# A change to a kernel

A Trainium2 kernel in raw Bass. Each change is traced through the code before it is run; then its result is given, and at the end why.

## The inputs

From the reference program:

~~~python
kernel_name = 'mk_xattn_ffn_d2_seqx_r4_4503e3'
~~~

The reference program's inputs, by name, type and shape:

~~~text
x: float32 [2, 512, 512]
ctx_2048: float32 [2, 1024, 512]
L0_ffn_gate_w: float32 [8, 512]
L0_ffn_w1: float32 [8, 512, 1024]
L0_ffn_w2: float32 [8, 1024, 512]
L0_ffn_w3: float32 [8, 512, 1024]
L1_xattn_Wq: float32 [512, 512]
L1_xattn_bq: float32 [512]
L1_xattn_Wkv: float32 [512, 1024]
L1_xattn_bkv: float32 [1024]
L1_xattn_Wp: float32 [512, 512]
L1_xattn_bp: float32 [512]
L1_ffn_w_gate: float32 [2048, 512]
L1_ffn_w_up: float32 [2048, 512]
L1_ffn_w_down: float32 [512, 2048]
L1_ffn_ln_weight: float32 [2048]
~~~

## The kernel

This version passes the check below. Parts that the changes do not touch are left out, as marked.

~~~python
from contextlib import ExitStack
import concourse.bass as bass
from concourse import mybir
F32 = mybir.dt.float32
BF16 = mybir.dt.bfloat16
F16 = mybir.dt.float16
I16 = mybir.dt.int16
I32 = mybir.dt.int32
U8 = mybir.dt.uint8
ALU = mybir.AluOpType
ACT = mybir.ActivationFunctionType
X = mybir.AxisListType.X
BYTES = {F32: 4, I32: 4, BF16: 2, F16: 2, I16: 2, U8: 1}
P = 128
B, SQ, SK, D = 2, 512, 1024, 512
H, HD = 16, 32
T = B * SQ
NT = T // P
NC = B * SK // P
KC = D // P
E, EH = 8, 1024
EC = EH // P
SLOTS = 2 * T // P + E - 1
FI = 2048
FC = FI // P
UNITS = B * H
QT, KT = SQ // P, SK // P
# ... lines 28 to 31 left out
KBLK, QBLK = 4, 4
KROW = KBLK * HD
VROW = KROW + 2
QROW = QBLK * HD
K3 = 3 * HD
K2 = 2 * HD
MAGIC = 12582912.0
# ... lines 39 to 44 left out
LN_EPS, RMS_EPS = 1e-5, 1e-6
CONSTS = 13
LN_STEPS = 3 * NT + 6
# ... lines 48 to 52 left out
def at(u):
    return u + 1
def past(u, n):
    return not isinstance(u, int) or u >= n
def within(u, n):
    return not isinstance(u, int) or u < n
def sweep(eng, n, body):
    for u in range(2):
        body(u, u, 0, u == 0, u == n - 1)
    pairs = max((n - 3) // 2, 0)
    if pairs:
        with eng.Fori(1, pairs + 1) as i:
            body(2 * i, 0, i, False, False)
            body(2 * i + 1, 1, i, False, False)
    for u in range(2 + 2 * pairs, n):
        body(u, u % 2, u // 2, False, u == n - 1)
def sweep4(eng, n, body):
    for u in range(4):
        body(u, u, 0, u == 0, u == n - 1)
    with eng.Fori(1, n // 4 - 1) as i:
        for a in range(4):
            body(4 * i + a, a, i, False, False)
    for u in range(n - 4, n):
        body(u, u % 4, u // 4, False, u == n - 1)
# ... lines 77 to 84 left out
def program(nc, x, ctx_in, gate_w, w1, w2, w3, Wq, bq, Wkv, bkv, Wp, bp, w_gate, w_up, w_down, ln_w, out):
    with ExitStack() as stack:
        def sem(name):
            return stack.enter_context(nc.semaphore(name))
        ARENA = 207 * 1024
        arena = stack.enter_context(nc.sbuf_tensor("arena", [P, ARENA], U8))
        scores = stack.enter_context(nc.psum_tensor("scores", [P, 4 * 512], F32))
        bank4 = stack.enter_context(nc.psum_tensor("bank4", [P, 512], F32))
        bank5 = stack.enter_context(nc.psum_tensor("bank5", [P, 512], F32))
        bank6 = stack.enter_context(nc.psum_tensor("bank6", [P, 512], F32))
        bank7 = stack.enter_context(nc.psum_tensor("bank7", [P, 512], F32))
        class Region:
            def __init__(self, start, end=ARENA):
                self.at, self.end = start, end
            def take(self, dtype, *shape):
                n = BYTES[dtype]
                for s in shape:
                    n *= s
                view = arena[:, self.at:self.at + n].bitcast(dtype)
                self.at += (n + 31) // 32 * 32
                assert self.at <= self.end, "the region is full"
                names = "abcdef"[:len(shape)]
                if len(shape) > 1:
                    sizes = {names[i]: shape[i] for i in range(len(shape))}
                    view = view.rearrange(f"p ({' '.join(names)}) -> p {' '.join(names)}", **sizes)
                return view
        kst_d = nc.dram_tensor("kst_d", (H, K3, B * SK), BF16, kind="Internal").ap()
        qst_d = nc.dram_tensor("qst_d", (H, K3, T), BF16, kind="Internal").ap()
        xs_d = nc.dram_tensor("xs_d", (SLOTS * P, D), F32, kind="Internal").ap()
        tern_d = nc.dram_tensor("tern_d", (3, P, FI * D // P), BF16, kind="Internal").ap()
        v_d = nc.dram_tensor("v_d", (NC, P, D), F32, kind="Internal").ap()
# ... lines 116 to 121 stand in the diff
        idb = keep.take(BF16, P)
        mask_q = keep.take(BF16, P)
        mask_k = keep.take(BF16, P)
        tri = keep.take(BF16, P)
        ones = keep.take(BF16, P)
        iota_e = keep.take(F32, E)
        iota_s = keep.take(F32, SLOTS + 1)
        stats = keep.take(F32, NT, 6)
        mv = keep.take(F32, NT, 2)
        std0 = keep.take(F32, NT)
        ln_t = keep.take(F32, 6, NT)
        wsums = keep.take(F32, NC, 3)
# ... lines 134 to 168 stand in the diff
        kA = [ra.take(BF16, KT, P) for _ in range(4)]
        kC = [ra.take(BF16, KT, P) for _ in range(4)]
        qA = [ra.take(BF16, QT, P) for _ in range(4)]
# ... lines 172 to 179 stand in the diff
        mparts = ra.take(BF16, QT, 2)
        osum = ra.take(F32, QT, HD)
        rl = ra.take(F32, QT)
        rm = Region(base)
        wbuf = [(rm.take(F32, 2, KC, EH), rm.take(F32, EC, D)) for _ in range(2)]
# ... lines 185 to 257 left out
        def context_parts(u):
            rows = kvrow.rearrange("p b h t c -> p b h (t c)")
            view = rows[:, bass.ds(u // KT, 1), :, bass.ds((u % KT) * KROW, KBLK * HD)]
            return view.rearrange("p b h (c d) -> p (b h) c d", d=HD)
# ... lines 262 to 267 left out
        w_rows = [w_gate, w_up, w_down.rearrange("o (c n) -> (o c) n", n=D)]
        def by_head(row):
            return row.rearrange("p (h d) -> p h d", h=H)
        def each(col, shape):
            return col.rearrange("p (n o) -> p n o", o=1).broadcast_to([P] + shape)
        x_t = x.rearrange("b (t p) d -> p (b t) d", p=P)
# ... lines 274 to 281 stand in the diff
        smax_done, max_done, m_step = sem("smax_done"), sem("max_done"), sem("m_step")
        st_done, exp_done, p1_done, p2_done = (sem(n) for n in ("st_done", "exp_done", "p1_done", "p2_done"))
        pv_done, oread_done, o_done = (sem(n) for n in ("pv_done", "oread_done", "o_done"))
        att_added = sem("att_added")
        gw_loaded, xs_zeroed = sem("gw_loaded"), sem("xs_zeroed")
# ... lines 287 to 308 left out
        p_ready = sem("p_ready")
        pT_in = [sem(f"pT_in{i}") for i in range(PBUF)]
# ... lines 311 to 317 stand in the diff
        lnw_loaded = sem("lnw_loaded")
        wT_in, wdT_in, bp_added = (sem(n) for n in ("wT_in", "wdT_in", "bp_added"))
# ... lines 320 to 324 left out
        stored = sem("stored")
# ... lines 326 to 361 stand in the diff
                sp.dma_start_transpose(qA[a], qrow[:, b, h].rearrange("p t c -> p (t c)")).then_inc(kq_in[a], 16)
            def stage_copies(u):
                a, k = u % 4, u // 4
                b, h = divmod(u, H)
                sp.wait_ge(kq_in[a], 32 * (k + 1))
                sp.dma_start(kC[a][0:K2], kA[a][0:K2]).then_inc(kq_copied[a], 16)
                sp.dma_start(qC[a][0:K2], qA[a][HD:HD + K2]).then_inc(kq_copied[a], 16)
# ... lines 369 to 372 left out
            for u in range(UNITS):
# ... lines 374 to 379 stand in the diff
            with sp.register("expert") as expert:
                def load_slot(u, a, k, first, last):
                    sp.reg_load(expert, slot_e[0:1, bass.ds(u, 1)])
                    e = sp.snap(expert)
                    if past(u, 2):
                        sp.wait_ge(xs_turned, at(u - 2))
                    if not first:
                        sp.dma_start(xsin[a], xs_d[bass.ds(u * P, P), :]).then_inc(xs_loaded[a], 16)
# ... lines 388 to 434 left out
        def _(pool):
# ... lines 436 to 452 left out
            made(pool.iota(iota_e, pattern=[[1, E]], base=0, channel_multiplier=0, allow_small_or_imprecise_dtypes=True))
# ... lines 454 to 475 stand in the diff
                for j in range(2):
                    pool.indirect_dma_start(xs_d, bass.IndirectOffsetOnAxis(ap=posi[:, j, t:t + 1], axis=0), xn[:, t, :], None).then_inc(scattered, 16)
            pool.wait_ge(scattered, 16 * 2 * NT)
            pool.wait_ge(v_step, 3)
            for g in range(NC // 4):
                a, tiles = g % 2, slice(4 * g, 4 * g + 4)
                if g >= 2:
                    pool.wait_ge(v_made, 3 * (g - 1))
                pool.dma_start(vchunk[a], v_d[tiles].rearrange("t p d -> p t d")).then_inc(v_back, 16)
                pool.wait_ge(v_back, 16 * (g + 1))
                pool.tensor_tensor(vchunk[a], vchunk[a], vinv.rearrange("p (o d) -> p o d", o=1).broadcast_to([P, 4, D]), ALU.mult).then_inc(v_made, 1)
                pool.wait_ge(v_made, 3 * g + 1)
                pool.tensor_scalar(vchunk[a], vchunk[a], MAGIC, None, ALU.add).then_inc(v_made, 1)
                pool.wait_ge(v_made, 3 * g + 2)
                pool.tensor_scalar(vint[:, tiles], vchunk[a], MAGIC, None, ALU.subtract).then_inc(v_made, 1)
            pool.wait_ge(scattered, 16 * 2 * NT)
            pool.wait_ge(w_mean, 3)
# ... lines 493 to 544 left out
            for h in range(H):
                bias_head(h)
                if h == 0:
                    pool.wait_ge(wp_loaded, 32)
                    pool.wait_ge(ln_step, 3 * LN_STEPS)
                if h < NT:
                    pool.tensor_tensor(xres[:, h], xres[:, h], bp_row, ALU.add).then_inc(bp_added, 1)
# ... lines 552 to 554 left out
                pool.tensor_tensor(hball[:, t], hball[:, t], lnw, ALU.mult).then_inc(fy_done, 1)
# ... lines 556 to 601 stand in the diff
                    pe.wait_ge(kq_in[b], 32 * (k + 1))
                if past(u, 1) or t >= 2:
                    pe.wait_ge(max_done, QT * u + t - 1)
# ... lines 605 to 609 left out
                pe.matmul(scores[:, s + 512 + n - P:s + 512 + n], idb, mask_q, start=False, stop=True).then_inc(smax_done, 1)
            def turn_m(u, b):
                pe.wait_ge(m_step, 2 * u + 2)
                view = bank6[:].bitcast(BF16)
# ... lines 614 to 616 left out
            def st(u, a, k, first, r):
                if k == 0:
                    pe.wait_ge(kq_copied[a], 32 * (r + 1))
# ... lines 620 to 627 stand in the diff
                qa, qc = qA[a].rearrange("p t n -> p (t n)"), qC[a].rearrange("p t n -> p (t n)")
                pe.matmul(bank[:, 0:w], kA[a][:, k], qa[:, SQ - w:SQ], start=True, stop=False)
                ins = pe.matmul(bank[:, 0:w], kC[a][0:K2 + 2, k], qc[0:K2 + 2, SQ - w:SQ], start=False, stop=not diag)
# ... lines 631 to 743 left out
            def turn_q(u, a, first):
# ... lines 745 to 747 left out
                for g, bank in enumerate((bank4, bank5)):
                    view = bank[:].bitcast(BF16)
# ... lines 750 to 774 left out
            def a1_pv(h, a, t, first):
                i = t % PBUF
                bank = (bank6, bank7)[a]
# ... lines 778 to 806 left out
            def turn_o(t):
# ... lines 808 to 811 left out
                bank = (bank4, bank5)[t % 2]
# ... lines 813 to 829 left out
            def turn_x4(t):
# ... lines 831 to 837 left out
                view = x4_bank(t)[:].bitcast(BF16)
# ... lines 839 to 856 left out
            def turn_hidden(t):
# ... lines 858 to 860 left out
                for g in range(2):
                    if t:
                        pe.wait_ge(fhT_ready, 2 * (t - 1) + g + 1)
                    view = scores[:, 1024 + g * 512:1536 + g * 512].bitcast(BF16)
# ... lines 865 to 878 left out
            for t in range(NT):
                pe.wait_ge(fhT_ready, 2 * t + 2)
                bank = (bank6, bank7)[t % 2]
# ... lines 882 to 891 left out
        def _(act):
            act.dma_start(wkv, Wkv.rearrange("(k p) n -> p k n", p=P)).then_inc(wkv_loaded, 16)
            act.dma_start(bkv_row, bkv.partition_broadcast(P)).then_inc(wkv_loaded, 16)
            def copy_ctx(u, a):
# ... lines 896 to 951 stand in the diff
            def att_unit(u, a, k, first, last):
                b = (a + 1) % 4
                for g in range(4):
                    for j in (2 * g, 2 * g + 1):
# ... lines 956 to 958 left out
                        act.activation(eP[:, OFF[j]:OFF[j] + WID[j]], (bank4, bank5)[j % 2][:, 0:WID[j]], ACT.Exp, scale=SCALE).then_inc(exp_done, 1)
                    if not first:
                        act.wait_ge(pv_done, 4 * (u - 1) + g + 1)
                    if g == 3 and not last:
                        copy_m(u + 1, b)
# ... lines 964 to 970 stand in the diff
                for t in range(NT):
                    act.wait_ge(turned, at(t))
                    act.activation(dst[:, :, t * P:(t + 1) * P], banks[t % 2][:].rearrange("p (c n) -> p c n", c=KC), ACT.Copy).then_inc(ready, 1)
            std(2)
            copy_rows(XT, xn_turned, xT_ready, (bank4, bank5))
            act.wait_ge(r_step, 2)
            act.activation(r8[1], r8[0], ACT.Exp).then_inc(r_exp, 1)
# ... lines 978 to 1022 left out
            def half(g):
# ... lines 1024 to 1043 left out
            for t in range(NT):
                for q in range(4):
# ... lines 1046 to 1053 left out
                    act.activation(sgb[:, q * 512:(q + 1) * 512], scores[:, (q % 2) * 512:(q % 2) * 512 + 512], ACT.Silu, scale=gscale[:, 0, t:t + 1]).then_inc(fsilu_done, 1)
# ... lines 1055 to 1061 left out
            root(7, std0[:, half(1)], fsm[:, 0, half(1)])
            for t in range(len(HIDDEN_TURNS), NT):
# ... lines 1064 to 1123 stand in the diff
                            lambda: dve.tensor_tensor(tmp[:, 2], var, tmp[:, 1], ALU.mult),
                            lambda: dve.tensor_tensor(tmp[:, 3], tmp[:, 2], std, ALU.add),
                            lambda: dve.reciprocal(tmp[:, 4], tmp[:, 3]),
                            lambda: dve.tensor_scalar(tmp[:, 1], tmp[:, 4], 2.0, None, ALU.mult)):
                    ins().then_inc(step, 1)
                    n += 1
                    dve.wait_ge(step, n)
                return n
            def tile_stats(j, t):
                dve.bn_stats(stats[:, t], xres[:, t]).then_inc(ln_step, 1)
                dve.wait_ge(ln_step, LN_STEPS * j + 2 * t + 1)
                dve.bn_aggr(mv[:, t], stats[:, t]).then_inc(ln_step, 1)
            def layer_norm(j, dst):
                n = LN_STEPS * j + 2 * NT
                dve.wait_ge(ln_step, n)
                dve.tensor_scalar(ln_t[:, 0], mv[:, :, 1], LN_EPS, None, ALU.add).then_inc(ln_var, 1)
                dve.wait_ge(ln_var, j + 1)
                n = rsqrt(ln_t[:, 0], std0, ln_t, (ln_std, j + 1), ln_step, n)
                dve.scalar_tensor_tensor(ln_t[:, 5], mv[:, :, 0], -1.0, ln_t[:, 1], ALU.mult, ALU.mult).then_inc(ln_step, 1)
                n += 1
                dve.wait_ge(ln_step, n)
# ... lines 1145 to 1178 stand in the diff
                if t == 0 and past(u, 1):
                    dve.wait_ge(m_step, 2 * u)
                dve.reduce_max(mx[:, t:t + 1], scores[:, s:s + 512 + (t + 1) * P], X).then_inc(max_done, 1)
            def split_m(u, first):
                dve.wait_ge(max_done, QT * u + QT)
# ... lines 1184 to 1226 left out
            for t in range(NT):
                dve.tensor_tensor(by_head(xres[:, t]), by_head(xres[:, t]), oatt[:, t // QT, :, t % QT], ALU.add).then_inc(att_added, 1)
                dve.wait_ge(att_added, at(t))
                tile_stats(1, t)
# ... lines 1231 to 1236 stand in the diff
                ins.then_inc(r_step, 1)
                n += 1
# ... lines 1239 to 1276 left out
            r(dve.tensor_tensor(cmp, te[2].rearrange("p (o e) -> p o e", o=1).broadcast_to([P, SLOTS + 1, E]),
                                each(iota_s, [SLOTS + 1, E]), ALU.is_le))
            r(dve.tensor_reduce(slot_f, cmp, X, ALU.add))
            r(dve.tensor_scalar(slot_e, slot_f, float(E - 1), None, ALU.min))
            assert n == R_STEPS
            dve.wait_ge(all_reduced, 1)
            dve.tensor_scalar(svrow, svrow, 1.0 / 127.0, 1e-8, ALU.mult, ALU.max).then_inc(v_step, 1)
            dve.wait_ge(v_step, 2)
            dve.reciprocal(vinv, svrow).then_inc(v_step, 1)
            def copy_slot(u, a):
                dve.wait_ge(xs_turned, at(u))
                dve.tensor_copy(xsT[a].rearrange("p c n -> p (c n)"), bank6[:, :]).then_inc(xsT_ready, 1)
            def slot(u, a, k, first, last):
                for half in range(2):
                    if not first:
                        dve.wait_ge(h_turned, 2 * (u - 1) + half + 1)
                    dve.wait_ge(silu_done, 2 * u + half + 1)
                    dve.wait_ge(up_done, 4 * u + 2 * half + 2)
                    dve.tensor_tensor(hb[:, half * 512:half * 512 + 512], scores[:, 1024 + half * 512:1536 + half * 512],
                                      sg[:, half * 512:half * 512 + 512], ALU.mult).then_inc(h_done, 1)
# ... lines 1297 to 1334 left out
            def read_scores(h, a, t, first):
# ... lines 1336 to 1338 left out
                for half in range(2):
                    s = half * 1024
                    dve.wait_ge(s_done, 2 * n + half + 1)
                    dve.tensor_scalar(ssb[i][:, s:s + 1024], scores[:, s:s + 1024], nsq[:, bass.ds(h, 1), t], None, ALU.mult, ALU.min,
                                      accum_out=nmx[i][:, half:half + 1]).then_inc(s_read, 1)
            def finish_head(h, a):
                bank = (bank6, bank7)[a]
# ... lines 1346 to 1379 left out
            def half(g):
# ... lines 1381 to 1502 left out
~~~

## The check

Each version is built for the chip and then run in the instruction-level simulator with its race detector on. The run must end, and the outputs must be finite and agree with the reference within bounds. A version can fail by a data race, a semaphore race, a deadlock, NaN or inf, wrong values, a read of memory that it has not written, or a refusal by the build. The simulator fills memory that was never written with NaN and refuses most reads of bytes that still belong to an earlier tile.

## Change 1, to the kernel above

~~~diff
--- before.py
+++ after.py
@@ -116,6 +116,7 @@
         ys_d = nc.dram_tensor("ys_d", (SLOTS * P, D), F32, kind="Internal").ap()
         keep = Region(0)
         xres = keep.take(F32, NT, D)
+        vint_at = keep.at
         vint = keep.take(BF16, NC, D)
         svrow = keep.take(F32, D)
         idf = keep.take(F32, P)
@@ -134,35 +135,40 @@
         wst = keep.take(F32, 5, 3)
         base = keep.at
         consts_made = sem("consts_made")
-        x_loaded = [sem(f"x_loaded{b}") for b in range(B)]
+        x_loaded = [sem(f"x_loaded{j}") for j in range(2)]
         wkv_loaded = sem("wkv_loaded")
-        ctx_loaded = [sem(f"ctx_loaded{a}") for a in range(2)]
+        ctx_loaded = [sem(f"ctx_loaded{a}") for a in range(4)]
         ctx_turned, ctxT_ready = sem("ctx_turned"), sem("ctxT_ready")
         c1_done, cr_done, c2_done, c3_done = (sem(n) for n in ("c1_done", "cr_done", "c2_done", "c3_done"))
         k_proj, v_proj, kf_done, vf_done = (sem(n) for n in ("k_proj", "v_proj", "kf_done", "vf_done"))
         k_step, kd_done = sem("k_step"), sem("kd_done")
         kq_done, kqr_done, krow_ready = (sem(n) for n in ("kq_done", "kqr_done", "krow_ready"))
-        k_turned, kT_ready = sem("k_turned"), sem("kT_ready")
+        kT_in = [sem(f"kT_in{a}") for a in range(2)]
         kst_stored = [sem(f"kst_stored{a}") for a in range(2)]
         ones_set = sem("ones_set")
-        v_step, all_reduced, v_stored, v_back, v_made = (
-            sem(n) for n in ("v_step", "all_reduced", "v_stored", "v_back", "v_made"))
+        v_step, all_reduced, v_back, v_made = (sem(n) for n in ("v_step", "all_reduced", "v_back", "v_made"))
+        v_stored = [sem(f"v_stored{a}") for a in range(2)]
+        vam_step = sem("vam_step")
         rk = Region(base)
         kvrow = rk.take(BF16, B, H, KT, KROW)
         after_kvrow = rk.at
         wkv = rk.take(F32, KC, 2 * D)
+        krow = [rk.take(BF16, H, 3, HD) for _ in range(2)]
+        kTbuf = [rk.take(BF16, 3 * HD * H // P, P) for _ in range(2)]
         bkv_row = rk.take(F32, 2 * D)
-        cin = [rk.take(F32, D) for _ in range(2)]
+        cin = [rk.take(F32, D) for _ in range(4)]
         cT = [rk.take(F32, KC, P) for _ in range(2)]
         cr = rk.take(F32, D)
         kf, kx, kr, kd, kqr = (rk.take(F32, H, HD) for _ in range(5))
         kam, ks, kinv = (rk.take(F32, H) for _ in range(3))
-        krow = [rk.take(BF16, H, 3, HD) for _ in range(2)]
-        kTbuf = [rk.take(BF16, H, P) for _ in range(2)]
-        vf = rk.take(F32, NC, D)
         wpiece = [rk.take(F32, 3, D) for _ in range(2)]
-        zero = rk.take(F32, D)
-        vam = kf.rearrange("p a b -> p (a b)")
+        after_kv = rk.at
+        spare = Region(vint_at)
+        zero = spare.take(F32, D)
+        vam = spare.take(F32, D)
+        qr_late = spare.take(F32, QT, D)
+        vabs = spare.take(F32, D)
+        assert spare.at <= vint_at + 2 * NC * D
         ra = Region(after_kvrow)
         qrow = ra.take(BF16, B, H, QT, QROW)
         vst = [ra.take(BF16, KT, VROW) for _ in range(2)]
@@ -172,8 +178,10 @@
         qC = [ra.take(BF16, QT, P) for _ in range(4)]
         oatt = ra.take(F32, B, H, QT, HD)
         xn0 = oatt.rearrange("p b h t d -> p (b h t d)").rearrange("p (t d) -> p t d", t=NT)
-        qr = Region(ra.at).take(F32, NT, D)
+        qr = Region(ra.at).take(F32, QT, D)
         eP = ra.take(F32, NP)
+        assert ra.at >= after_kv
+        vf = Region(ra.at).take(F32, 2, D)
         p1 = ra.take(F16, NP)
         p2 = ra.take(F16, NP)
         mx = ra.take(F32, QT)
@@ -274,8 +282,7 @@
         out_t = out.rearrange("b (t p) d -> p (b t) d", p=P)
         ctx_t = ctx_in.rearrange("b (t p) d -> (b t) p d", p=P)
         ln_step, ln_var, ln_std = sem("ln_step"), sem("ln_var"), sem("ln_std")
-        qs12, qs_r, qs3 = (sem(n) for n in ("qs12", "qs_r", "qs3"))
-        qrow_ready = sem("qrow_ready")
+        qs_step = sem("qs_step")
         v_in = [sem(f"v_in{a}") for a in range(2)]
         kq_in, kq_copied = ([sem(f"{n}{a}") for a in range(4)] for n in ("kq_in", "kq_copied"))
         m_turned, m_ready = sem("m_turned"), sem("m_ready")
@@ -311,7 +318,7 @@
         av_done, a_post = sem("av_done"), sem("a_post")
         o_turned, oT_ready, o_proj, o_added = (sem(n) for n in ("o_turned", "oT_ready", "o_proj", "o_added"))
         wpiece_loaded = [sem(f"wpiece_loaded{a}") for a in range(2)]
-        wpiece_done, wsum_done, w_mean = (sem(n) for n in ("wpiece_done", "wsum_done", "w_mean"))
+        wpiece_done, w_mean = (sem(n) for n in ("wpiece_done", "w_mean"))
         w_in = [sem(f"w_in{a}") for a in range(2)]
         w_step, tern_made = sem("w_step"), sem("tern_made")
         tern_stored = [sem(f"tern_stored{a}") for a in range(2)]
@@ -326,36 +333,52 @@
         block = stack.enter_context(nc.Block())
         @block.sync
         def _(sp):
+            k_rows = kst_d.rearrange("h r n -> (h r) n").rearrange("(m p) n -> p m n", p=P)
+            def load_ctx(u):
+                if u >= 4:
+                    sp.wait_ge(ctx_turned, u - 3)
+                    sp.wait_ge(c1_done, u - 3)
+                    sp.wait_ge(cr_done, u - 3)
+                sp.dma_start(cin[u % 4], ctx_t[u]).then_inc(ctx_loaded[u % 4], 16)
+            def load_pieces(u):
+                if u >= 2:
+                    sp.wait_ge(wpiece_done, u - 1)
+                for w in range(3):
+                    sp.dma_start(wpiece[u % 2][:, w], w_rows[w][u * P:(u + 1) * P, :]).then_inc(wpiece_loaded[u % 2], 16)
+            def load_x(t):
+                if t >= 2:
+                    sp.wait_ge(ln_step, 2 * (t - 1))
+                sp.dma_start(xres[:, t], x_t[:, t]).then_inc(x_loaded[t % 2], 16)
             def store_v(u):
-                sp.wait_ge(vf_done, at(u))
-                sp.dma_start(v_d[bass.ds(u, 1)].rearrange("t p d -> p (t d)"), vf[:, bass.ds(u, 1)].rearrange("p u d -> p (u d)")).then_inc(v_stored, 16)
-            def load_ctx(u, a, k, first, last):
-                if past(u, 2):
-                    sp.wait_ge(ctx_turned, at(u - 2))
-                    sp.wait_ge(c1_done, at(u - 2))
-                    sp.wait_ge(cr_done, at(u - 2))
-                sp.dma_start(cin[a], ctx_t[bass.ds(u, 1)].rearrange("a p d -> p (a d)")).then_inc(ctx_loaded[a], 16)
-                if past(u, 2):
-                    sp.wait_ge(wpiece_done, at(u - 2))
-                for w in range(3):
-                    sp.dma_start(wpiece[a][:, w], w_rows[w][bass.ds(u * P, P), :]).then_inc(wpiece_loaded[a], 16)
-                if past(u, 2):
+                sp.wait_ge(vf_done, u + 1)
+                sp.dma_start(v_d[u], vf[:, u % 2]).then_inc(v_stored[u % 2], 16)
+            def turn_k(u):
+                sp.wait_ge(krow_ready, u + 1)
+                if u >= 2:
+                    sp.wait_ge(kst_stored[u % 2], 16 * (u // 2))
+                sp.dma_start_transpose(kTbuf[u % 2], krow[u % 2].rearrange("p h c d -> p (h c d)")).then_inc(kT_in[u % 2], 16)
+            for u in range(2):
+                load_ctx(u)
+            for u in range(NC):
+                if u + 2 < NC:
+                    load_ctx(u + 2)
+                if u % 2 == 0:
+                    load_x(u // 2)
+                load_pieces(u)
+                if u >= 2:
                     store_v(u - 2)
-            sweep(sp, NC, load_ctx)
-            for b in range(B):
-                sp.dma_start(xres[:, b * QT:(b + 1) * QT, :], x_t[:, b * QT:(b + 1) * QT, :]).then_inc(x_loaded[b], 16)
+                    turn_k(u - 2)
             for u in (NC - 2, NC - 1):
                 store_v(u)
+                turn_k(u)
             sp.wait_ge(consts_made, CONSTS + 1)
-            for s in range(SLOTS):
-                sp.dma_start(xs_d[s * P:(s + 1) * P, :], zero).then_inc(xs_zeroed, 16)
-            sp.wait_ge(qrow_ready, 1)
-            for a in range(2):
-                sp.wait_ge(kst_stored[a], 16 * (NC // 2))
-            sp.wait_ge(ones_set, 6)
             def stage_turned(u):
                 a, k = u % 4, u // 4
                 b, h = divmod(u, H)
+                if b == 0:
+                    sp.wait_ge(qs_step, 4 + 2 * (h // (H // 2)))
+                else:
+                    sp.wait_ge(ones_set, 11)
                 if u >= 4:
                     sp.wait_ge(st_done, KT * (u - 3))
                 sp.dma_start_transpose(kA[a], kvrow[:, b, h].rearrange("p t c -> p (t c)")).then_inc(kq_in[a], 16)
@@ -374,6 +397,10 @@
                 if u + 1 < UNITS:
                     stage_turned(u + 1)
                 stage_copies(u)
+                if 2 <= u < 2 + SLOTS:
+                    sp.dma_start(xs_d[(u - 2) * P:(u - 1) * P, :], zero).then_inc(xs_zeroed, 16)
+            for a in range(2):
+                sp.wait_ge(kst_stored[a], 16 * (NC // 2))
             sp.wait_ge(att_added, NT)
             sp.dma_start(gw[0:E, :], gate_w).then_inc(gw_loaded, 16)
             sp.wait_ge(r_step, R_STEPS)
@@ -454,22 +481,37 @@
             made(pool.iota(iota_s, pattern=[[1, SLOTS + 1]], base=0, channel_multiplier=0, allow_small_or_imprecise_dtypes=True))
             assert n == CONSTS
             pool.memset(zero, 0.0).then_inc(consts_made, 1)
-            def store_k(u, a, k, first, last):
-                pool.wait_ge(kT_ready, 2 * u + 2)
-                pool.dma_start(kst_d[:, :, bass.ds(u * P, P)].rearrange("h r n -> r h n"), kTbuf[a][0:K3]).then_inc(kst_stored[a], 16)
-            sweep(pool, NC, store_k)
-            pool.wait_ge(v_step, 1)
-            pool.partition_all_reduce(svrow, vam, P, bass.bass_isa.ReduceOp.absmax).then_inc(all_reduced, 1)
-            pool.wait_ge(all_reduced, 1)
-            pool.wait_ge(wsum_done, 1)
-            pool.partition_all_reduce(wst[:, 1], wst[:, 0], P, bass.bass_isa.ReduceOp.add).then_inc(all_reduced, 1)
-            pool.wait_ge(all_reduced, 2)
-            pool.wait_ge(qrow_ready, 1)
+            k_rows = kst_d.rearrange("h r n -> (h r) n").rearrange("(m p) n -> p m n", p=P)
+            for u in range(NC):
+                pool.wait_ge(kT_in[u % 2], 16 * (u // 2 + 1))
+                pool.dma_start(k_rows[:, :, u * P:(u + 1) * P], kTbuf[u % 2]).then_inc(kst_stored[u % 2], 16)
+            pool.wait_ge(consts_made, CONSTS + 1)
+            pool.wait_ge(ln_step, LN_STEPS)
             for a in range(4):
                 pool.memset(kC[a][K2:K2 + 2].rearrange("p t n -> p (t n)"), 1.0).then_inc(ones_set, 1)
                 pool.wait_ge(ones_set, a + 1)
             for a in range(2):
                 pool.memset(vst[a][:, :, KROW:VROW], 1.0).then_inc(ones_set, 1)
+                pool.wait_ge(ones_set, 5 + a)
+            for a in range(2):
+                pool.wait_ge(kst_stored[a], 16 * (NC // 2))
+            rows = xn0[:, QT:NT].rearrange("p t (h d) -> p t h d", h=H)
+            rest = qr_late.rearrange("p t (h d) -> p t h d", h=H)
+            parts = qrow[:, 1].rearrange("p h t (c d) -> p t h c d", d=HD)
+            pool.tensor_copy(parts[:, :, :, 1], rows).then_inc(ones_set, 1)
+            pool.wait_ge(ones_set, 7)
+            pool.tensor_copy(parts[:, :, :, 3], rows).then_inc(ones_set, 1)
+            pool.tensor_tensor(rest, rows, parts[:, :, :, 1], ALU.subtract).then_inc(ones_set, 1)
+            pool.wait_ge(ones_set, 9)
+            pool.tensor_copy(parts[:, :, :, 2], rest).then_inc(ones_set, 1)
+            pool.wait_ge(ones_set, 10)
+            pool.tensor_tensor(parts[:, :, :, 0], rest, parts[:, :, :, 2], ALU.subtract).then_inc(ones_set, 1)
+            pool.wait_ge(vam_step, NC + 1)
+            pool.partition_all_reduce(svrow, vam, P, bass.bass_isa.ReduceOp.absmax).then_inc(all_reduced, 1)
+            pool.wait_ge(all_reduced, 1)
+            pool.wait_ge(qs_step, 7)
+            pool.partition_all_reduce(wst[:, 1], wst[:, 0], P, bass.bass_isa.ReduceOp.add).then_inc(all_reduced, 1)
+            pool.wait_ge(all_reduced, 2)
             pool.wait_ge(r_step, R_STEPS)
             pool.wait_ge(xs_zeroed, 16 * SLOTS)
             for t in range(NT):
@@ -556,46 +598,33 @@
         @block.tensor
         def _(pe):
             pe.wait_ge(consts_made, CONSTS)
-            def turn_k(u, a):
-                pe.wait_ge(krow_ready, at(u))
-                if past(u, 1):
-                    pe.wait_ge(kT_ready, 2 * u)
-                for g, bank in enumerate((bank4, bank5)):
-                    view = bank[:].bitcast(BF16)
-                    for h in range(8):
-                        ins = pe.transpose(view[0:K3, h * P:(h + 1) * P],
-                                           krow[a][:, 8 * g + h].rearrange("p c d -> p (c d)"), idb)
-                    ins.then_inc(k_turned, 1)
             def turn_ctx(u, a, k):
                 pe.wait_ge(ctx_loaded[a], 16 * (k + 1))
-                if past(u, 1):
-                    pe.wait_ge(ctxT_ready, at(u - 1))
+                if past(u, 2):
+                    pe.wait_ge(ctxT_ready, at(u - 2))
                 for c in range(KC):
-                    ins = pe.transpose(bank6[:, c * P:(c + 1) * P], cin[a][:, c * P:(c + 1) * P], idf)
+                    ins = pe.transpose((bank6, bank4)[a % 2][:, c * P:(c + 1) * P], cin[a][:, c * P:(c + 1) * P], idf)
                 ins.then_inc(ctx_turned, 1)
             def kv_tile(u, a, k, first, last):
                 if first:
                     turn_ctx(0, 0, 0)
                 if not last:
-                    turn_ctx(u + 1, 1 - a, k + a)
+                    turn_ctx(u + 1, (a + 1) % 4, k + (a + 1) // 4)
                 pe.wait_ge(ctxT_ready, at(u))
                 if first:
                     pe.wait_ge(wkv_loaded, 32)
-                else:
-                    pe.wait_ge(kf_done, at(u - 1))
+                if past(u, 2):
+                    pe.wait_ge(kf_done, at(u - 2))
+                s = 1024 * (a % 2)
                 for c in range(KC):
-                    ins = pe.matmul(scores[:, 0:D], cT[a][:, c], wkv[:, c, 0:D], start=c == 0, stop=c == KC - 1)
+                    ins = pe.matmul(scores[:, s:s + D], cT[a % 2][:, c], wkv[:, c, 0:D], start=c == 0, stop=c == KC - 1)
                 ins.then_inc(k_proj, 1)
-                if not first:
-                    pe.wait_ge(vf_done, at(u - 1))
+                if past(u, 2):
+                    pe.wait_ge(vf_done, at(u - 2))
                 for c in range(KC):
-                    ins = pe.matmul(scores[:, D:2 * D], cT[a][:, c], wkv[:, c, D:2 * D], start=c == 0, stop=c == KC - 1)
+                    ins = pe.matmul(scores[:, s + D:s + 2 * D], cT[a % 2][:, c], wkv[:, c, D:2 * D], start=c == 0, stop=c == KC - 1)
                 ins.then_inc(v_proj, 1)
-                if not first:
-                    turn_k(u - 1, 1 - a)
-                if last:
-                    turn_k(u, a)
-            sweep(pe, NC, kv_tile)
+            sweep4(pe, NC, kv_tile)
             def smax(u, b, t, k):
                 s = 1024 * (t % 2)
                 if t == 0:
@@ -620,8 +649,8 @@
                     pe.wait_ge(m_ready, at(u))
                 if not (first and k < 2):
                     pe.wait_ge(exp_done, KT * u + k - 1)
-                else:
-                    pe.wait_ge(kT_ready, 2 * NC)
+                elif k == 0:
+                    pe.wait_ge(ones_set, 6)
                 bank = (bank4, bank5)[k % 2]
                 w = WID[k]
                 diag = k >= HALF
@@ -896,56 +925,66 @@
                 if past(u, 2):
                     act.wait_ge(v_proj, at(u - 2))
                 act.wait_ge(ctx_turned, at(u))
-                act.activation(cT[a].rearrange("p c n -> p (c n)"), bank6[:, :], ACT.Copy).then_inc(ctxT_ready, 1)
-            def first_part(u, a):
+                act.activation(cT[a % 2].rearrange("p c n -> p (c n)"), (bank6, bank4)[a % 2][:, :], ACT.Copy).then_inc(ctxT_ready, 1)
+            def first_part(u, a, j):
+                if past(u, 2):
+                    act.wait_ge(kT_in[a % 2], 16 * j)
                 act.wait_ge(kd_done, at(u))
-                act.activation(krow[a][:, :, 0], kd, ACT.Copy).then_inc(kq_done, 1)
+                act.activation(krow[a % 2][:, :, 0], kd, ACT.Copy).then_inc(kq_done, 1)
             def second_part(u, a):
                 act.wait_ge(kqr_done, at(u))
-                act.activation(krow[a][:, :, 1], kqr, ACT.Copy).then_inc(kq_done, 1)
+                act.activation(krow[a % 2][:, :, 1], kqr, ACT.Copy).then_inc(kq_done, 1)
+            def abs_v(u):
+                act.wait_ge(vf_done, u + 1)
+                act.wait_ge(vam_step, u + 1)
+                act.activation(vabs, vf[:, u % 2], ACT.Abs).then_inc(c2_done, 1)
             def kv_tile(u, a, k, first, last):
                 if first:
                     copy_ctx(0, 0)
                 if not last:
-                    copy_ctx(u + 1, 1 - a)
+                    copy_ctx(u + 1, (a + 1) % 4)
                 if not first:
-                    first_part(u - 1, 1 - a)
+                    first_part(u - 1, (a - 1) % 4, 2 * k + (a - 1) // 2)
                 act.wait_ge(ctx_loaded[a], 16 * (k + 1))
                 parts = context_parts(u)
                 act.activation(parts[:, :, 0:3:2], cin[a].rearrange("p (h o d) -> p h o d", h=H, o=1).broadcast_to([P, H, 2, HD]),
                                ACT.Copy).then_inc(c1_done, 1)
                 if not first:
-                    second_part(u - 1, 1 - a)
+                    second_part(u - 1, (a - 1) % 4)
                 act.wait_ge(cr_done, at(u))
                 act.activation(parts[:, :, 1], by_head(cr), ACT.Copy).then_inc(c2_done, 1)
+                if last:
+                    std(1)
                 if not first:
-                    copy_kT(u - 1, 1 - a, k - 1 + a)
+                    abs_v(u - 1)
+                act.wait_ge(wpiece_loaded[a % 2], 48 * (2 * k + a // 2 + 1))
+                for w in range(3):
+                    ins = act.activation(wpiece[a % 2][:, w], wpiece[a % 2][:, w], ACT.Abs, accum_out=wsums[:, u, w:w + 1])
+                ins.then_inc(wpiece_done, 1)
                 if last:
-                    first_part(u, a)
+                    first_part(u, a, 2 * k + a // 2)
                     second_part(u, a)
-                    copy_kT(u, a, k)
-            def copy_kT(u, a, k):
-                if past(u, 2):
-                    act.wait_ge(kst_stored[a], 16 * k)
-                for g, bank in enumerate((bank4, bank5)):
-                    act.wait_ge(k_turned, 2 * u + g + 1)
-                    act.activation(kTbuf[a][0:K3, 8 * g:8 * g + 8].rearrange("p h n -> p (h n)"),
-                                   bank[:].bitcast(BF16)[0:K3, :], ACT.Copy).then_inc(kT_ready, 1)
-            act.preload_act_table(ACT.Copy)
-            sweep(act, NC, kv_tile)
+                    abs_v(u)
             def std(n):
                 act.wait_ge(ln_var, n)
                 act.activation(std0, ln_t[:, 0], ACT.Sqrt).then_inc(ln_std, 1)
-            std(1)
-            act.wait_ge(all_reduced, 1)
-            for b in range(B):
-                act.wait_ge(ln_step, LN_STEPS - NT + (b + 1) * QT)
-                rows = xn0[:, b * QT:(b + 1) * QT].rearrange("p t (h d) -> p t h d", h=H)
-                parts = qrow[:, b].rearrange("p h t (c d) -> p t h c d", d=HD)
-                for blk in (1, 3):
-                    act.activation(parts[:, :, :, blk], rows, ACT.Copy).then_inc(qs12, 1)
-                act.wait_ge(qs_r, b + 1)
-                act.activation(parts[:, :, :, 2], qr[:, b * QT:(b + 1) * QT].rearrange("p t (h d) -> p t h d", h=H), ACT.Copy).then_inc(qs12, 1)
+            act.preload_act_table(ACT.Copy)
+            for u in range(NC):
+                kv_tile(u, u % 4, u // 4, u == 0, u == NC - 1)
+            act.preload_act_table(ACT.Exp)
+            rows = xn0[:, 0:QT].rearrange("p t (h d) -> p t h d", h=H)
+            parts = qrow[:, 0].rearrange("p h t (c d) -> p t h c d", d=HD)
+            rest = qr.rearrange("p t (h d) -> p t h d", h=H)
+            act.wait_ge(ln_step, LN_STEPS - NT + QT)
+            for g in range(2):
+                hs = slice(g * H // 2, (g + 1) * H // 2)
+                act.activation(parts[:, :, hs, 1], rows[:, :, hs], ACT.Copy).then_inc(kq_done, 1)
+            for g in range(2):
+                hs = slice(g * H // 2, (g + 1) * H // 2)
+                act.wait_ge(qs_step, g + 1)
+                act.activation(parts[:, :, hs, 2], rest[:, :, hs], ACT.Copy).then_inc(kq_done, 1)
+            for a in range(2):
+                act.wait_ge(v_stored[a], 16 * (NC // 2))
             def copy_m(u, b):
                 act.wait_ge(m_turned, at(u))
                 act.activation(qC[b][K2:K2 + 2].rearrange("p t n -> p (t n)"), bank6[:].bitcast(BF16)[K2:K2 + 2, 0:SQ], ACT.Copy).then_inc(m_ready, 1)
@@ -964,7 +1003,6 @@
                     act.wait_ge(exp_done, KT * u + 2 * g + 2)
                     s, e = OFF[2 * g], OFF[2 * g + 1] + WID[2 * g + 1]
                     act.activation(p1[:, s:e], eP[:, s:e], ACT.Copy).then_inc(p1_done, 1)
-            act.preload_act_table(ACT.Exp)
             copy_m(0, 0)
             sweep4(act, UNITS, att_unit)
             def copy_rows(dst, turned, ready, banks):
@@ -1064,60 +1102,6 @@
                 copy_hidden(t)
         @block.vector
         def _(dve):
-            def less_first_part(u, a):
-                dve.wait_ge(kq_done, 2 * u + 1)
-                dve.wait_ge(kd_done, at(u))
-                dve.tensor_tensor(kqr, kd, krow[a][:, :, 0], ALU.subtract).then_inc(kqr_done, 1)
-            def third_part(u, a):
-                dve.wait_ge(kq_done, 2 * u + 2)
-                dve.wait_ge(kqr_done, at(u))
-                dve.tensor_tensor(krow[a][:, :, 2], kqr, krow[a][:, :, 1], ALU.subtract).then_inc(krow_ready, 1)
-            def kv_tile(u, a, k, first, last):
-                parts = context_parts(u)
-                if not first:
-                    less_first_part(u - 1, 1 - a)
-                dve.wait_ge(c1_done, at(u))
-                if not first:
-                    dve.wait_ge(c3_done, at(u - 1))
-                dve.tensor_tensor(by_head(cr), by_head(cin[a]), parts[:, :, 0], ALU.subtract).then_inc(cr_done, 1)
-                dve.wait_ge(k_proj, at(u))
-                if first:
-                    dve.wait_ge(wkv_loaded, 32)
-                dve.tensor_tensor(kf.rearrange("p h d -> p (h d)"), scores[:, 0:D], bkv_row[:, 0:D], ALU.add).then_inc(kf_done, 1)
-                if not first:
-                    third_part(u - 1, 1 - a)
-                dve.wait_ge(kf_done, at(u))
-                dve.tensor_reduce(kam, kf, X, ALU.max, apply_absolute_value=True).then_inc(k_step, 1)
-                dve.wait_ge(k_step, 5 * u + 1)
-                dve.tensor_scalar(ks, kam, 1.0 / 127.0, 1e-8, ALU.mult, ALU.max).then_inc(k_step, 1)
-                dve.wait_ge(k_step, 5 * u + 2)
-                dve.reciprocal(kinv, ks).then_inc(k_step, 1)
-                dve.wait_ge(k_step, 5 * u + 3)
-                dve.tensor_tensor(kx, kf, each(kinv, [H, HD]), ALU.mult).then_inc(k_step, 1)
-                dve.wait_ge(k_step, 5 * u + 4)
-                dve.tensor_scalar(kr, kx, MAGIC, MAGIC, ALU.add, ALU.subtract).then_inc(k_step, 1)
-                dve.wait_ge(k_step, 5 * u + 5)
-                dve.tensor_tensor(kd, kr, each(ks, [H, HD]), ALU.mult).then_inc(kd_done, 1)
-                dve.wait_ge(v_proj, at(u))
-                dve.tensor_tensor(vf[:, bass.ds(u, 1)].rearrange("p u d -> p (u d)"), scores[:, D:2 * D], bkv_row[:, D:2 * D], ALU.add).then_inc(vf_done, 1)
-                dve.wait_ge(c2_done, at(u))
-                dve.tensor_tensor(parts[:, :, 3], by_head(cr), parts[:, :, 1], ALU.subtract).then_inc(c3_done, 1)
-                dve.wait_ge(wpiece_loaded[a], 48 * (k + 1))
-                dve.tensor_reduce(wsums[:, bass.ds(u, 1)].rearrange("p u w -> p (u w)"), wpiece[a], X, ALU.add,
-                                  apply_absolute_value=True).then_inc(wpiece_done, 1)
-                if last:
-                    less_first_part(u, a)
-                    third_part(u, a)
-            sweep(dve, NC, kv_tile)
-            dve.wait_ge(wpiece_done, NC)
-            dve.tensor_reduce(wst[:, 0], wsums.rearrange("p u w -> p w u"), X, ALU.add).then_inc(wsum_done, 1)
-            dve.wait_ge(vf_done, NC)
-            dve.tensor_reduce(vam, vf.rearrange("p t d -> p d t"), X, ALU.max, apply_absolute_value=True).then_inc(v_step, 1)
-            dve.wait_ge(all_reduced, 2)
-            dve.tensor_scalar(wst[:, 2], wst[:, 1], 1.0 / (FI * D), 1e-5, ALU.mult, ALU.max).then_inc(w_mean, 1)
-            dve.wait_ge(w_mean, 1)
-            for j, half in ((3, 0.5), (4, -0.5)):
-                dve.tensor_scalar(wst[:, j], wst[:, 2], half, None, ALU.mult).then_inc(w_mean, 1)
             def rsqrt(var, std, tmp, ready, step, n):
                 dve.wait_ge(ready[0], ready[1])
                 for ins in (lambda: dve.reciprocal(tmp[:, 1], std),
@@ -1145,34 +1129,92 @@
                 for t in range(NT):
                     dve.tensor_scalar(dst[:, t], xres[:, t], ln_t[:, 1, t:t + 1], ln_t[:, 5, t:t + 1], ALU.mult, ALU.add).then_inc(ln_step, 1)
                 assert n + NT == LN_STEPS * (j + 1)
-            for b in range(B):
-                dve.wait_ge(x_loaded[b], 16)
-            for a in range(2):
-                dve.wait_ge(kst_stored[a], 16 * (NC // 2))
-            dve.wait_ge(v_step, 1)
-            dve.wait_ge(v_stored, 16 * NC)
-            dve.wait_ge(krow_ready, NC)
+            def less_first_part(u, a):
+                dve.wait_ge(kq_done, 2 * u + 1)
+                dve.wait_ge(kd_done, at(u))
+                dve.tensor_tensor(kqr, kd, krow[a % 2][:, :, 0], ALU.subtract).then_inc(kqr_done, 1)
+            def third_part(u, a):
+                dve.wait_ge(kq_done, 2 * u + 2)
+                dve.wait_ge(kqr_done, at(u))
+                dve.tensor_tensor(krow[a % 2][:, :, 2], kqr, krow[a % 2][:, :, 1], ALU.subtract).then_inc(krow_ready, 1)
+            def kv_tile(u, a, k, first, last):
+                parts = context_parts(u)
+                if not first:
+                    less_first_part(u - 1, (a - 1) % 4)
+                if a % 2:
+                    t = 2 * k + a // 2
+                    dve.wait_ge(x_loaded[a // 2], 16 * (k + 1))
+                    tile_stats(0, t)
+                if last:
+                    dve.wait_ge(ln_step, 2 * NT)
+                    dve.tensor_scalar(ln_t[:, 0], mv[:, :, 1], LN_EPS, None, ALU.add).then_inc(ln_var, 1)
+                dve.wait_ge(c1_done, at(u))
+                if not first:
+                    dve.wait_ge(c3_done, at(u - 1))
+                dve.tensor_tensor(by_head(cr), by_head(cin[a]), parts[:, :, 0], ALU.subtract).then_inc(cr_done, 1)
+                s = 1024 * (a % 2)
+                dve.wait_ge(k_proj, at(u))
+                if first:
+                    dve.wait_ge(wkv_loaded, 32)
+                dve.tensor_tensor(kf.rearrange("p h d -> p (h d)"), scores[:, s:s + D], bkv_row[:, 0:D], ALU.add).then_inc(kf_done, 1)
+                if not first:
+                    third_part(u - 1, (a - 1) % 4)
+                dve.wait_ge(kf_done, at(u))
+                dve.tensor_reduce(kam, kf, X, ALU.max, apply_absolute_value=True).then_inc(k_step, 1)
+                dve.wait_ge(k_step, 5 * u + 1)
+                dve.tensor_scalar(ks, kam, 1.0 / 127.0, 1e-8, ALU.mult, ALU.max).then_inc(k_step, 1)
+                dve.wait_ge(k_step, 5 * u + 2)
+                dve.reciprocal(kinv, ks).then_inc(k_step, 1)
+                dve.wait_ge(k_step, 5 * u + 3)
+                dve.tensor_tensor(kx, kf, each(kinv, [H, HD]), ALU.mult).then_inc(k_step, 1)
+                dve.wait_ge(k_step, 5 * u + 4)
+                dve.tensor_scalar(kr, kx, MAGIC, MAGIC, ALU.add, ALU.subtract).then_inc(k_step, 1)
+                dve.wait_ge(k_step, 5 * u + 5)
+                dve.tensor_tensor(kd, kr, each(ks, [H, HD]), ALU.mult).then_inc(kd_done, 1)
+                dve.wait_ge(v_proj, at(u))
+                if past(u, 2):
+                    dve.wait_ge(v_stored[a % 2], 16 * (2 * k + a // 2))
+                dve.tensor_tensor(vf[:, a % 2], scores[:, s + D:s + 2 * D], bkv_row[:, D:2 * D], ALU.add).then_inc(vf_done, 1)
+                dve.wait_ge(c2_done, max(1, 2 * u))
+                dve.tensor_tensor(parts[:, :, 3], by_head(cr), parts[:, :, 1], ALU.subtract).then_inc(c3_done, 1)
+                if not first:
+                    widen(u - 1)
+            def widen(u):
+                dve.wait_ge(c2_done, 2 * u + 3 if u < NC - 1 else 2 * NC)
+                dve.wait_ge(vam_step, u + 1)
+                dve.tensor_tensor(vam, vabs, vam, ALU.max).then_inc(vam_step, 1)
+            dve.memset(vam, 0.0).then_inc(vam_step, 1)
+            for u in range(NC):
+                kv_tile(u, u % 4, u // 4, u == 0, u == NC - 1)
+            n = rsqrt(ln_t[:, 0], std0, ln_t, (ln_std, 1), ln_step, 2 * NT)
+            dve.scalar_tensor_tensor(ln_t[:, 5], mv[:, :, 0], -1.0, ln_t[:, 1], ALU.mult, ALU.mult).then_inc(ln_step, 1)
+            less_first_part(NC - 1, (NC - 1) % 4)
+            dve.wait_ge(wpiece_done, NC)
+            dve.wait_ge(ln_step, n + 1)
             for t in range(NT):
-                tile_stats(0, t)
-            layer_norm(0, xn0)
-            for b in range(B):
-                s = slice(b * QT, (b + 1) * QT)
-                rows = xn0[:, s].rearrange("p t (h d) -> p t h d", h=H)
-                rest = qr[:, s].rearrange("p t (h d) -> p t h d", h=H)
-                parts = qrow[:, b].rearrange("p h t (c d) -> p t h c d", d=HD)
-                dve.wait_ge(qs12, 3 * b + 1)
-                dve.wait_ge(ln_step, LN_STEPS)
-                dve.tensor_tensor(rest, rows, parts[:, :, :, 1], ALU.subtract).then_inc(qs_r, 1)
-                dve.wait_ge(qs12, 3 * b + 3)
-                dve.wait_ge(qs_r, b + 1)
-                dve.tensor_tensor(parts[:, :, :, 0], rest, parts[:, :, :, 2], ALU.subtract).then_inc(qs3, 1)
-            dve.wait_ge(qs3, B)
-            dve.wait_ge(qs12, 3 * B)
+                if t == QT:
+                    third_part(NC - 1, (NC - 1) % 4)
+                dve.tensor_scalar(xn0[:, t], xres[:, t], ln_t[:, 1, t:t + 1], ln_t[:, 5, t:t + 1], ALU.mult, ALU.add).then_inc(ln_step, 1)
+            assert n + 1 + NT == LN_STEPS
+            rows = xn0[:, 0:QT].rearrange("p t (h d) -> p t h d", h=H)
+            parts = qrow[:, 0].rearrange("p h t (c d) -> p t h c d", d=HD)
+            rest = qr.rearrange("p t (h d) -> p t h d", h=H)
+            dve.wait_ge(ln_step, LN_STEPS)
+            for g in range(2):
+                hs = slice(g * H // 2, (g + 1) * H // 2)
+                dve.wait_ge(kq_done, 2 * NC + g + 1)
+                dve.tensor_tensor(rest[:, :, hs], rows[:, :, hs], parts[:, :, hs, 1], ALU.subtract).then_inc(qs_step, 1)
+            for g in range(2):
+                hs = slice(g * H // 2, (g + 1) * H // 2)
+                dve.tensor_copy(parts[:, :, hs, 3], parts[:, :, hs, 1]).then_inc(qs_step, 1)
+                dve.wait_ge(kq_done, 2 * NC + 3 + g)
+                dve.wait_ge(qs_step, g + 1)
+                dve.tensor_tensor(parts[:, :, hs, 0], rest[:, :, hs], parts[:, :, hs, 2], ALU.subtract).then_inc(qs_step, 1)
+            widen(NC - 1)
+            dve.tensor_reduce(wst[:, 0], wsums.rearrange("p u w -> p w u"), X, ALU.add).then_inc(qs_step, 1)
             dve.wait_ge(c3_done, NC)
-            dve.wait_ge(c2_done, NC)
+            dve.wait_ge(c2_done, 2 * NC)
             dve.wait_ge(c1_done, NC)
-            dve.wait_ge(xs_zeroed, 16 * SLOTS)
-            dve.memset(rl, 1.0).then_inc(qrow_ready, 1)
             def take_max(u, t):
                 s = 1024 * (t % 2)
                 dve.wait_ge(smax_done, QT * u + t + 1)
@@ -1231,6 +1273,11 @@
             layer_norm(1, xn)
             dve.wait_ge(gw_turned, 1)
             dve.tensor_copy(gwT.rearrange("p c e -> p (c e)"), bank6[:, 0:KC * E]).then_inc(gwT_ready, 1)
+            dve.wait_ge(all_reduced, 2)
+            dve.tensor_scalar(wst[:, 2], wst[:, 1], 1.0 / (FI * D), 1e-5, ALU.mult, ALU.max).then_inc(w_mean, 1)
+            dve.wait_ge(w_mean, 1)
+            for j, half in ((3, 0.5), (4, -0.5)):
+                dve.tensor_scalar(wst[:, j], wst[:, 2], half, None, ALU.mult).then_inc(w_mean, 1)
             n = 0
             def r(ins):
                 nonlocal n
~~~

### Trace

1. Hunks in order.
- Memory: `spare` over `vint` holds `zero`, `vam`, `qr_late`, `vabs`. `cin` grows to 4, `krow`/`kTbuf` move up, `vf` shrinks to 2 slots over `p1`, and `qr` halves.
- Semaphores: `kT_in`, `vam_step`, `qs_step` are new and `v_stored` is split in two. `k_turned`, `kT_ready`, `qs12`, `qs_r`, `qs3`, `qrow_ready`, `wsum_done` are gone.
- SP: unrolled loads, K turned by DMA, `xs_d` zeroed inside the attention loop, `kst_stored` waited after it.
- Pool: K stores, `ones_set` up to 11, query parts of batch 1, two all-reduces.
- PE: context turns alternate bank6/bank4, projections alternate scores halves, `sweep4`; `st` waits `ones_set`.
- ACT: `abs_v`, Abs sums of `wpiece`, query parts of batch 0.
- DVE: LN 0 interleaved, running `widen`; the old `vam` reduction is removed; `w_mean` moves after `layer_norm(1)`.

2. Space. `spare` takes 2048+2048+8192+2048 = 14336 bytes against 16384 of `vint`, which closes. From `after_kvrow`, `wkv` is 0-16384, `krow` ends at 22528, `kTbuf` at 28672, `bkv_row` at 32768. `qrow` is exactly 0-32768, so batch 0 lies on `wkv` and batch 1 on `krow`, `kTbuf`, `bkv_row`. `cin` ends at 40960, `cT` 45056, `cr` 47104, the five K buffers 57344, `wpiece` 69824. `xn0` is 61504-77888 and `qr` 77888-86080.

3. Do the overlays have readers left? ACT writes `qrow[:, 0]` after `act.wait_ge(ln_step, LN_STEPS - NT + QT)`. DVE increments that after its tile-15 wait on `v_proj` 16, so PE has finished with `wkv`. Pool writes `qrow[:, 1]` after `ln_step` LN_STEPS and both `kst_stored` at 128; each store followed its `kT_in`. DVE writes `xn0` over `wpiece` after `dve.wait_ge(wpiece_done, NC)`. These three are ordered.

4. PE loop. `sweep4` with n=16 runs u=0..3, `Fori(1, 3)` gives 4..11, then 12..15. At u=0, `turn_ctx(1, 1, 0)` writes bank4 while ACT reads bank6. At u=5, `turn_ctx(6, 2, 1)` waits `ctx_loaded[2]` 32 and `ctxT_ready` 5, which frees bank6 from tile 4. At u=14, tile 15 goes to bank4 behind `ctxT_ready` 14. Scores halves are freed by `kf_done`/`vf_done` at u-1. No bank is shared unguarded.

5. `c2_done` counts. Tile 0 gives 1. Tile u gives 2u for the `cr` copy and 2u+1 for `abs_v(u-1)`, and the last `abs_v(15)` gives 32. `max(1, 2 * u)` is 1, 2, 30 at u=0, 1, 15. `widen(0)` waits 3, `widen(14)` 31, `widen(15)` 32. All match.

6. `vam_step`: the memset gives 1 and `widen(u)` gives u+2, ending at 17. `abs_v(u)` waits u+1, so `vabs` is not overwritten early. Pool waits NC+1 = 17. Is `vf[u % 2]` overwritten while `abs_v(u-2)` reads it? DVE ran `widen(u-2)` at the end of tile u-1, so no; the DMA read is held by `v_stored[a % 2]`.

7. Circular wait within the tiles? ACT tile u needs PE `turn_ctx(u+1)`, DVE `kd(u-1)`, `kqr(u-1)` and `cr(u)`; DVE gives each before waiting on ACT's later instructions. `first_part(15)` waits `kT_in[1]` 112, the seven odd tiles 1..13. `turn_k(13)` is issued by SP in iteration 15, after `krow_ready` 14 from DVE tile 14. `std(1)` at tile 15 follows `ln_var` from DVE tile 15, and DVE reaches `rsqrt` only after `widen(14)`. The tiles run through.

8. LN and query counts. 2·8 stats, 5 in `rsqrt`, 1 and 8 make 30 = LN_STEPS. `kq_done` is 32, then 33..36; DVE waits 33, 34, 35, 36. `qs_step` runs 1, 2 (subtractions), 3, 4 (group 0), 5, 6 (group 1), 7 (`wst`). SP waits 4 for h<8 and 6 after, so each group has all four parts.

9. Can ACT's Exp write `eP` over `qr` before DVE's group-1 subtraction has read it? `st` stands behind `m_ready`, from `copy_m(0, 0)`, which needs `turn_m`, which waits `m_step` 2 from DVE's `split_m`, later on DVE than that subtraction. Ordered.

10. K by DMA: `krow` columns h·96+c·32+d become rows m·128+p of `kTbuf`, and `k_rows` of `kst_d` uses the same order. The transposes are all issued from SP; the Trainium skill warns of two transposing streams, and there is one here among the printed lines.

11. Removed increments. The old DVE block had `dve.tensor_reduce(vam, ...).then_inc(v_step, 1)`, awaited by Pool with `pool.wait_ge(v_step, 1)` and by DVE. The new block replaces those with `vam_step`. Which other lines use `v_step`? The unchanged DVE code after routing reads: `dve.wait_ge(all_reduced, 1)`, then `dve.tensor_scalar(svrow, ...).then_inc(v_step, 1)`, then `dve.wait_ge(v_step, 2)`, then `dve.reciprocal(vinv, svrow).then_inc(v_step, 1)`. Pool has `pool.wait_ge(v_step, 3)`.

12. The count before the change: the `vam` reduction gives 1, `svrow` gives 2, the wait for 2 passes, the reciprocal gives 3, and Pool passes. After it: no added line increments `v_step`, only `vam_step`. The `svrow` instruction brings it to 1 and DVE then waits for 2. The only other printed increment is the reciprocal, which stands behind that very wait on the same queue. No hunk alters either line. Could an omitted line supply the missing increment? The old sequence 1, 2, 3 is complete with the printed three, so an earlier extra increment would have let the old wait for 2 pass before `svrow` was written.

13. What hangs: DVE never reaches `slot` or the second attention. Pool stops at `v_step` 3 after the scatters, before the `vchunk` loop, and everything after it starves. Is DVE certain to arrive? `all_reduced` reaches 2 through `vam_step` 17 and `qs_step` 7, neither of which needs later DVE work, so it arrives on every schedule.

14. Remaining places. `w_mean` is now produced after `layer_norm(1)`, behind `all_reduced` 2, so it comes in time for Pool's wait of 3. `xs_zeroed` gets SLOTS = 23 stores at u=2..24, within 32 units. Pool's reads of `xn0` rows 4..7 end before SP's `ones_set` 11 releases batch 1, whose results overwrite them in `oatt`. The readers of `kst_d` and the loads of `vst` lie in left-out lines.

15. Weighing. No unordered access was found in the reworked first phase. The lost increment of `v_step` is certain on every schedule: DVE should stand for ever at `dve.wait_ge(v_step, 2)` with the value 1, and Pool at 3. The forecast is a deadlock.

Verdict before the run: it deadlocks (chance of passing: 3 in 100).

### Result

The version deadlocked.

~~~text
DeadlockException: Deadlock detected!
simulate(): machine quiescent with 11 timeline(s) still parked — deadlock:
  Core 0: DVE waits for an instruction of its own.
  The program has branches, so an instruction said to be still to come may never run.
  Core 0: DVE is stuck at I-8882 (Reciprocal, kernel.py:1332): v_step (Sem128) is 1 and must be >= 2. DVE I-8882 (Reciprocal, kernel.py:1332) would add 1, but DVE is stuck at it.
  Core 0: SP is stuck at I-10155 (FusedRegOps, just before kernel.py:417): up_done (Sem185) is 0 and must be >= 4. PE I-3716 (Matmult, kernel.py:750) would add 1, but comes 4 instructions after I-3712, where PE is stuck; 19 more instructions would add to it.
  Core 0: ACT is stuck at I-7112 (Activation, kernel.py:1021): up_done (Sem185) is 0 and must be >= 1. PE I-3716 (Matmult, kernel.py:750) would add 1, but comes 4 instructions after I-3712, where PE is stuck; 19 more instructions would add to it.
  Core 0: PL is stuck at I-1285 (DMACopy, kernel.py:526): v_step (Sem128) is 1 and must
~~~

## Trying a fix

Steps 11 to 13 found this: DVE is stuck at the Reciprocal with `v_step` at 1, needing 2, and PL's DMACopy wait, cut after "must", is Pool's for 3. Only two increments remain, so the two waits must become 1 and 2.

~~~diff
--- before.py
+++ after.py
@@ -519,5 +519,5 @@
                     pool.indirect_dma_start(xs_d, bass.IndirectOffsetOnAxis(ap=posi[:, j, t:t + 1], axis=0), xn[:, t, :], None).then_inc(scattered, 16)
             pool.wait_ge(scattered, 16 * 2 * NT)
-            pool.wait_ge(v_step, 3)
+            pool.wait_ge(v_step, 2)
             for g in range(NC // 4):
                 a, tiles = g % 2, slice(4 * g, 4 * g + 4)
@@ -1329,5 +1329,5 @@
             dve.wait_ge(all_reduced, 1)
             dve.tensor_scalar(svrow, svrow, 1.0 / 127.0, 1e-8, ALU.mult, ALU.max).then_inc(v_step, 1)
-            dve.wait_ge(v_step, 2)
+            dve.wait_ge(v_step, 1)
             dve.reciprocal(vinv, svrow).then_inc(v_step, 1)
             def copy_slot(u, a):
~~~

The `svrow` scaling brings `v_step` to 1, which now releases the reciprocal; that brings it to 2, which releases Pool's `vchunk` loop. Both waits still cover their producers, and no memory moves. The risks are a wait on `v_step` in a left-out line with the old numbers, and a fault in the later phases, which the deadlock kept from running. Those phases are mostly untouched, so a pass is likely. Chance of passing: 84 in 100.

The patched version passed the check.

The pass confirms that the two lowered waits end the deadlock, and that no wait in a left-out line, and no fault that the deadlock hid, fails the check; the patched version was not run on a chip. The patch cures the fault: each wait again names its producer's increment. It adds no order and gives up nothing of the change. No printed line shows another place to mend. Neither hunk was tested alone.

## Why change 1 failed

The rule is plain arithmetic in the code: a wait above every increment that can come before it never ends. Before the change, the reduction of `vam` supplied the first of the three increments that these waits counted. A chip would hang too (not run); the Trainium skill's page on hangs lists unsatisfiable semaphore waits as a cause.

The trace in hindsight. The forecast was right, and steps 11 to 13 decided it. Step 9 leans on `split_m` and `turn_m`, whose bodies are partly left out, and step 14 leaves the readers of `kst_d` and `vst` open. The deadlock did not settle those doubts; the patched version's pass shows only that the simulator found no fault in them.

To carry over. When a change moves a producer to a new semaphore, recount every remaining wait on the old one, in the untouched code of each engine, and check that the increments able to come before it still reach its value.
